# A change to a kernel

A Trainium2 kernel in raw Bass. Each change is traced through the code before it is run; then its result is given, and at the end why.

## The inputs

From the reference program:

~~~python
kernel_name = 'mk_flamingo_gated_d2_seqx_r8_64de3c'
~~~

The reference program's inputs, by name, type and shape:

~~~text
x: float32 [2, 256, 128]
ctx_1024: float32 [2, 512, 128]
g_xattn: float32 [2]
g_ffn: float32 [2]
L0_xattn_Wq: float32 [128, 128]
L0_xattn_bq: float32 [128]
L0_xattn_Wk: float32 [128, 128]
L0_xattn_bk: float32 [128]
L0_xattn_Wv: float32 [128, 128]
L0_xattn_bv: float32 [128]
L0_xattn_Wo: float32 [128, 128]
L0_xattn_bo: float32 [128]
L0_ffn_gate_w: float32 [8, 128]
L0_ffn_ln_w: float32 [128]
L0_ffn_ln_b: float32 [128]
L0_ffn_fc1s: float32 [8, 512, 128]
L0_ffn_b1s: float32 [8, 512]
L0_ffn_fc2s: float32 [8, 128, 512]
L0_ffn_b2s: float32 [8, 128]
L1_xattn_W_Q: float32 [128, 128]
L1_xattn_b_Q: float32 [128]
L1_xattn_W_K: float32 [128, 128]
L1_xattn_b_K: float32 [128]
L1_xattn_W_V: float32 [128, 128]
L1_xattn_b_V: float32 [128]
L1_xattn_W_O: float32 [128, 128]
L1_xattn_b_O: float32 [128]
L1_ffn_router_w: float32 [16, 128]
L1_ffn_gate_up_proj: float32 [16, 128, 256]
L1_ffn_down_proj: float32 [16, 128, 128]
L1_ffn_shared_gate_w: float32 [512, 128]
L1_ffn_shared_up_w: float32 [512, 128]
L1_ffn_shared_down_w: float32 [128, 512]
~~~

## The kernel

This version passes the check below. Parts that the changes do not touch are left out, as marked.

~~~python
from contextlib import ExitStack
import concourse.bass as bass
from concourse import mybir
P = 128
D = 128
NB = 2
SQ = 256
SK = 512
T = NB * SQ
NT = T // P
KC = SK // P
H = 16
DH = D // H
EPS = 1e-5
SCALE = DH ** -0.5
E0 = 8
CAP0 = T // E0
FF0 = 512
FC0 = FF0 // P
PR0 = E0 * CAP0 // P
E1 = 16
F1 = 128
WIN = 128
LAST = T - WIN
PLACES = T + WIN
WIDE = PLACES + WIN
PC1 = PLACES // P
MORE = T // WIN
SF = 512
SFC = SF // P
TERMS = [(i, j) for i in range(3) for j in range(3)]
NROW = len(TERMS) * DH
MROW = NROW
TERM_END = 64
GH = 4
NG = H // GH
UNITS = NB * NG
C_VEC = 0
V_BQ, V_BK, V_BV, V_LNW, V_LNB, V_BQ1, V_BK1, V_BV1 = range(8)
C_B1 = 8
C_GATE = C_B1 + E0 * FC0
C_ROUT = C_GATE + E0
C_END = C_ROUT + E1
K_ID = 0
K_HE = K_ID + P
K_HS = K_HE + H
K_RANK = K_HS + H
K_WSEL = K_RANK + E1
K_TRI = K_WSEL + PR0 * 3 * E0
K_IOTA = K_TRI + P
K_ONE = K_IOTA + CAP0
K_END = K_ONE + P
ALU = mybir.AluOpType
ACT = mybir.ActivationFunctionType
AX_X = mybir.AxisListType.X
# ... lines 56 to 58 left out
def build(nc, x, small, consts, selq, onerows, gates, rows, ctxT, w0, w1, fc1T, fc2, b2, shGU, shD, gateup, down, kscr, out):
    with ExitStack() as ctx:
        def sb(name, shape, dt=F32):
            return ctx.enter_context(nc.sbuf_tensor(name, shape, dt))
        def sem(name):
            return ctx.enter_context(nc.semaphore(name))
        bank = ctx.enter_context(nc.psum_tensor("bank", [P, 8, 512], F32))
# ... lines 66 to 72 left out
        w1_sb = sb("w1_sb", [P, 4, D])
# ... lines 74 to 76 left out
        shGU_sb = sb("shGU_sb", [P, 2, SF])
# ... lines 78 to 80 left out
        def vec(n):
            return small_sb[:, C_VEC + n:C_VEC + n + 1]
        arena = sb("arena", [P, 6 * NT * SK])
        def at(pos, n, pattern, dt=F32, **k):
            v = arena[:, pos:pos + n]
            return (v.bitcast(dt) if dt is not F32 else v).rearrange(pattern, **k)
        def view(n, pattern, **k):
            return at(n * NT * SK, NT * SK, pattern, **k)
        down_sb = view(0, "p (e d) -> p e d", e=E1)
        res_b = sb("res_b", [P, NT, D])
        res = [res_b, x_sb, res_b, x_sb]
        ln_in = [x_sb, res[0], res[1], res[2]]
        normed = [sb(f"normed{k}", [P, NT, D]) for k in range(2)] * 2
        normedT = [sb(f"normedT{k}", [P, NT, P]) for k in range(2)] * 2
# ... lines 95 to 98 left out
        tanhg = sb("tanhg", [P, 4])
# ... lines 100 to 108 left out
        xb_sb = sb("xb", [P, NT, D])
# ... lines 110 to 112 left out
        def late_view(at, n, pattern, dt=F32, **k):
            v = late[:, at:at + n]
            return (v.bitcast(dt) if dt is not F32 else v).rearrange(pattern, **k)
# ... lines 116 to 123 left out
        att = [sb("att", [P, NT, H, DH])] * 2
        attT = [sb("attT", [P, NT, P])] * 2
# ... lines 126 to 128 left out
        score = sb("score", [P, NT, E0])
# ... lines 130 to 184 left out
        sel1 = late_view(0, 1280, "p (i s) -> p i s", BF16, i=NT)
        sel1T = at(2 * GH * KC * SQ, PC1 * T, "p (c t) -> p c t", c=PC1)
        zT = late_view(1280, WIDE, "p s -> p s")
        sgate = va1_flat[:, 1792:2816].rearrange("p (k s) -> p k s", k=2)
# ... lines 189 to 194 left out
        iota_places = late_view(6912, PLACES, "p s -> p s")
        L = {n: sem("load_" + n) for n in ("x", "small", "const", "gates", "rows", "ctx", "selq", "w0", "w1", "fc1", "fc2",
                                           "b2", "sh", "gu", "down")}
        S = {n: sem(n) for n in (
            "half_set", "vchain", "gchain", "tanh_done", "consts_bf", "bvcol_set", "k0_ps", "v0_ps", "k0_sb", "va0_sb",
            "bias0_ps", "bias0_sb", "xb0", "xb1", "nT0_ps", "nT0_sb", "q0_ps", "q0_sb", "sc0_ps", "shift0", "probs0_sb",
            "p0T_ps", "p0T_sb", "pv0_ps", "att0", "attT0_ps", "attT0_sb", "o0_ps", "nT1_ps", "nT1_sb", "lg0_ps",
            "sh0", "ex0", "score_sb", "scT_ps", "chosenT_sb", "chosen_ps", "chosen_sb", "cum0_ps", "sel0_sb",
            "sel0T_ps", "sel0T_sb", "yn_sb", "yn_p1", "yn_r1", "yn_p2", "yn_p3", "score3_sb", "yT_ps", "yT_sb",
            "kept_ps", "kept_sb", "b2w_sb", "fc1_ps", "hid_sb", "hidg_sb", "fc2_ps", "moe0_sb", "sc_ps", "xg_sb",
            "k1_ps", "v1_ps", "bias1_ps", "k1_sb", "va1_zero", "va1_sb", "bias1_sb", "k3_sb", "kpack_zero", "qpack_zero", "kpack_in", "nT2_ps",
            "nT2_sb", "q1_ps", "q1_sb", "q3_sb", "ring_full", "ring_free", "minus_max_set", "mrow_ps", "mrow_sb", "mrow_in", "qp_ps", "qpack_sb", "kscr_out", "s1_ps",
            "probs1_sb", "pv1_ps", "outT1_sb", "attT1_ps", "attT1_sb", "o1_ps", "nT3_ps", "nT3_sb", "lg1_ps",
            "mx16_sb", "sig_e", "oh_sb", "cum1_ps", "sel1_sb", "zn_sb", "zn_p1", "zn_r1", "zn_p2", "zn_p3",
            "shg_ps", "shg_sb", "shh_sb", "shd_ps", "xs_sb", "sel1T_ps", "sel1T_sb", "zT_ps", "zT_sb", "gu_ps", "gate1_sb", "hid1_sb",
            "down_ps", "moe1T_sb", "moe1_ps", "moe1_sb", "iota_places_set", "count_ps", "starts_set", "general_set", "final_ps", "res3", "sigma_sb", "stored")}
        LN_MV = [sem(f"ln_meanvar{k}") for k in range(5)]
        LN_RS = [sem(f"ln_rstd{k}") for k in range(5)]
        RES = sem("residual")
        LN_N = sem("ln_normed")
        PACKB = [6, 2, 3, 4, 7]
        SELB = [2, 2, 3, 3, 7]
        FINB = [0, 1, 2, 3]
        SCB = [6, 7, 0, 1]
        block = ctx.enter_context(nc.Block())
        @block.sync
        def _(sp):
            sp.dma_start(x_sb[:], x).then_inc(L["x"], 16)
            sp.dma_start(const_sb[:], consts).then_inc(L["const"], 16)
            sp.dma_start(ctxT_sb[:], ctxT).then_inc(L["ctx"], 16)
            sp.dma_start(w0_sb[:], w0).then_inc(L["w0"], 16)
            sp.dma_start(w1_sb[:], w1).then_inc(L["w1"], 16)
            sp.dma_start(selq_bf[:], selq).then_inc(L["selq"], 16)
            sp.dma_start(fc1T_sb[:], fc1T).then_inc(L["fc1"], 16)
            sp.dma_start(fc2_sb[:], fc2).then_inc(L["fc2"], 16)
            sp.dma_start(shGU_sb[:], shGU).then_inc(L["sh"], 16)
            sp.dma_start(shD_sb[:], shD).then_inc(L["sh"], 16)
            sp.wait_ge(S["kpack_zero"], 1)
            sp.dma_start(kpack[MROW:MROW + 2, :, :], onerows).then_inc(S["kpack_in"], 16)
            sp.wait_ge(S["k3_sb"], 1)
            sp.dma_start(kscr, k3[:]).then_inc(S["kscr_out"], 16)
            sp.wait_ge(S["kscr_out"], 16)
            for n, (i, j) in enumerate(TERMS):
# ... lines 238 to 240 left out
            sp.dma_start(gateup_sb, gateup).then_inc(L["gu"], 16)
            for u in range(UNITS):
                b, g = divmod(u, NG)
                sp.wait_ge(S["mrow_sb"], u + 1)
                for part in range(2):
                    sp.dma_start(qpack[MROW + part:MROW + part + 1, g * GH:(g + 1) * GH, b * SQ:(b + 1) * SQ],
                                 mrow[part * GH:(part + 1) * GH, u % 2, :]).then_inc(S["mrow_in"], 16)
            sp.wait_ge(S["pv1_ps"], UNITS)
            sp.dma_start(down_sb, down).then_inc(L["down"], 16)
            for i in range(NT):
                sp.wait_ge(S["res3"], i + 1)
                sp.dma_start(out[:, i, :], res[3][:, i, :]).then_inc(S["stored"], 16)
            sp.wait_ge(S["stored"], 16 * NT)
        @block.gpsimd
        def _(pool):
# ... lines 256 to 262 left out
            def ln_rstd(k, i):
                pool.wait_ge(LN_MV[k], i + 1)
                pool.tensor_scalar(rstd[:, k, i:i + 1], meanvar[:, k, i, 1:2], EPS, None, ALU.add)\
                    .then_inc(S["gchain"], 1)
                gc[0] += 1
                pool.wait_ge(S["gchain"], gc[0])
                pool.tensor_tensor(rstd[:, k, i:i + 1], rstd[:, k, i:i + 1], minus_half[:, i:i + 1], ALU.pow)\
                    .then_inc(LN_RS[k], 1)
            gc = [0]
            def link(ins):
                gc[0] += 1
                ins.then_inc(S["gchain"], 1)
                pool.wait_ge(S["gchain"], gc[0])
            def residual_bias(l, src):
                pool.wait_ge(S["tanh_done"], 1)
                pool.wait_ge(S[f"bias{l}_sb"], 1)
                link(pool.tensor_scalar(gbias[:, l, :], bias[:, l, :], tanhg[:, l:l + 1], None, ALU.mult))
                if l:
                    pool.wait_ge(RES, (1 + 1) * NT)
                for i in range(NT):
                    pool.tensor_tensor(xb_sb[:, i, :], src[:, i, :], gbias[:, l, :], ALU.add).then_inc(S[f"xb{l}"], 1)
            for i in range(NT):
                ln_rstd(0, i)
# ... lines 286 to 296 left out
            for i in range(NT):
                pool.wait_ge(LN_RS[4], i + 1)
                pool.tensor_scalar(yn[:, i, :], normed[1][:, i, :], meanvar[:, 4, i, 0:1], rstd[:, 4, i:i + 1],
                                   ALU.subtract, ALU.mult).then_inc(S["yn_sb"], 1)
            pool.wait_ge(S["yn_p1"], 1)
            pool.tensor_tensor(ynr[:], yn[:], yn3[:, 0, :, :], ALU.subtract).then_inc(S["yn_r1"], 1)
# ... lines 303 to 316 left out
            for i in range(NT):
                if i == 0:
                    link(pool.tensor_scalar(xg[:], normed[1][:], tanhg[:, 2:3], None, ALU.mult))
                pool.tensor_tensor(xg[:, i, :], xg[:, i, :], res[0][:, i, :], ALU.add).then_inc(S["xg_sb"], 1)
            pool.wait_ge(S["kept_sb"], 1)
            pool.wait_ge(L["b2"], 16)
# ... lines 323 to 332 left out
            for i in range(NT):
                ln_rstd(3, i)
            pool.wait_ge(S["s1_ps"], UNITS * GH)
            pool.iota(iota_places, [[1, PLACES]], base=0, channel_multiplier=0,
                      allow_small_or_imprecise_dtypes=True).then_inc(S["iota_places_set"], 1)
# ... lines 338 to 347 left out
        def _(pe):
            def mm(o, lhsT, rhs, start=True, stop=True, **k):
                return pe.matmul(o, lhsT, rhs, start=start, stop=stop, **k)
# ... lines 351 to 354 left out
            def transpose(o, src, n=P):
                return pe.transpose(o, src, ident[0:n, 0:n])
            pe.wait_ge(L["const"], 16)
            for i in range(NT):
                pe.wait_ge(LN_N, 0 * NT + i + 1)
                transpose(bank[:, 4 + i, 0:P], normed[0][:, i, :]).then_inc(S["nT0_ps"], 1)
            for i in range(NT):
                pe.wait_ge(S["nT0_sb"], i + 1)
                if i >= 2:
                    pe.wait_ge(S["q0_sb"], i - 1)
                mm(bank[:, 2 + i % 2, 0:P], w0_sb[:, 0, :], normedT[0][:, i, :]).then_inc(S["q0_ps"], 1)
            pe.wait_ge(S["k0_sb"], NB)
            for i in range(NT):
# ... lines 368 to 392 left out
            for i in range(NT):
                pe.wait_ge(S["att0"], i + 1)
                transpose(bank[:, i, 0:P], att[0][:, i, :, :]).then_inc(S["attT0_ps"], 1)
            for i in range(NT):
                pe.wait_ge(S["attT0_sb"], i + 1)
                mm(bank[:, 4 + i, 0:D], attT[0][:, i, :], w0_sb[:, 3, :]).then_inc(S["o0_ps"], 1)
            for i in range(NT):
                pe.wait_ge(LN_N, 1 * NT + i + 1)
                transpose(bank[:, i, 0:P], normed[1][:, i, :]).then_inc(S["nT1_ps"], 1)
            pe.wait_ge(L["small"], 16)
            for i in range(NT):
# ... lines 404 to 412 left out
            for b in range(NB):
                mm(bank[:, b, :], w1_sb[:, 1, :], ctxT_sb[:, b * SK:(b + 1) * SK]).then_inc(S["k1_ps"], 1)
            for c in range(NB * KC):
                mm(bank[:, 2 + c // KC, (c % KC) * P:(c % KC + 1) * P], ctxT_sb[:, c * P:(c + 1) * P],
                   w1_sb[:, 2, :]).then_inc(S["v1_ps"], 1)
            mm(bank[:, 6, 0:D], bvcol[:, 1, :], w1_sb[:, 3, :], stop=False)
            mm(bank[:, 6, 0:D], const_sb[0:1, K_ONE:K_ONE + P], rows_sb[0:1, 1, :], start=False).then_inc(S["bias1_ps"], 1)
# ... lines 420 to 424 left out
            def count_before(pb, mask, n):
                for i in range(NT):
                    for k in range(i):
                        mm(bank[:, pb, i * n:(i + 1) * n], ones_bf[:], mask[:, k, :], start=k == 0, stop=False)
                    ins = mm(bank[:, pb, i * n:(i + 1) * n], tri_bf[:], mask[:, i, :], start=i == 0)
                return ins
# ... lines 431 to 482 left out
            for i in range(NT):
                pe.wait_ge(LN_N, 2 * NT + i + 1)
                transpose(bank[:, 2 + i, 0:P], normed[2][:, i, :]).then_inc(S["nT2_ps"], 1)
            for i in range(NT):
                pe.wait_ge(S["nT2_sb"], i + 1)
                mm(bank[:, SCB[i], 0:P], w1_sb[:, 0, :], normedT[2][:, i, :]).then_inc(S["q1_ps"], 1)
            pe.wait_ge(S["q1_sb"], NT)
            pe.wait_ge(S["q3_sb"], 1)
            pe.wait_ge(L["selq"], 16)
            ring = [0]
            def next_ring():
                n = ring[0]
                ring[0] += 1
                before = [k for k in range(n) if RING_BANK[k] == RING_BANK[n]]
                if not before:
                    if RING_BANK[n] == PACKB[GH]:
                        pe.wait_ge(S["qpack_sb"], H)
                elif RING[before[-1]][0] == "max":
                    pe.wait_ge(S["mrow_sb"], RING[before[-1]][1] + 1)
                else:
                    pe.wait_ge(S["ring_free"], READ[before[-1]])
                return RING_BANK[n]
            def pack_q(h):
                if h >= GH:
                    pe.wait_ge(S["qpack_sb"], h)
                for part in range(3):
                    ins = mm(bank[0:NROW, PACKB[min(h, GH)], :], selq_bf[:, part, h, :], q3[:, part, :],
                             start=part == 0, stop=part == 2)
                ins.then_inc(S["qp_ps"], 1)
            def raw_scores(u, j, qt):
                b, g = divmod(u, NG)
                h = g * GH + j
                t0 = b * SQ + qt * P
                r = next_ring()
                mm(bank[:, r, :], qpack[:, h, t0:t0 + P], kpack[:, h, b * SK:(b + 1) * SK])\
                    .then_inc(S["ring_full"], 1)
            def max_rows(u):
                r = next_ring()
                pe.wait_ge(S["minus_max_set"], u + 1)
                for qt in range(2):
                    ins = pe.transpose(bank[0:2 * GH, r, :].bitcast(BF16)[:, qt * P:(qt + 1) * P],
                                       minus_max[:, u % 2, qt, :, :], ident_bf[:])
                ins.then_inc(S["mrow_ps"], 1)
            def scores(u, j):
# ... lines 527 to 529 left out
                if n >= 2:
                    pe.wait_ge(S["probs1_sb"], n - 1)
                if j == 0:
                    pe.wait_ge(S["mrow_in"], 32 * (u + 1))
# ... lines 534 to 538 left out
            def weighted(u, kc):
                b, g = divmod(u, NG)
                if kc == 0:
                    pe.wait_ge(S["probs1_sb"], (u + 1) * GH)
                    if u >= 1:
                        pe.wait_ge(S["outT1_sb"], u)
                for j in range(GH):
                    ins = mm(bank[32 * j:32 * j + 32, 6, 0:SQ], va1[:, b * KC + kc, g * GH + j, :],
                             probs1[:, (u % 2) * GH + j, kc, :], start=kc == 0, stop=kc == KC - 1)
                if kc == KC - 1:
                    ins.then_inc(S["pv1_ps"], 1)
            def out_rows(u):
                pe.wait_ge(S["outT1_sb"], u + 1)
                r = next_ring()
                for qt in range(2):
                    ins = transpose(bank[:, r, qt * P:(qt + 1) * P], outT1[:, u % 2, qt * P:(qt + 1) * P])
                ins.then_inc(S["ring_full"], 1)
            pack_q(0)
            pack_q(1)
            pe.wait_ge(S["kpack_in"], 16 * (len(TERMS) + 1))
            for s in range(UNITS + 5):
                for j in range(GH):
                    if s < min(UNITS, NG):
                        pe.wait_ge(S["qpack_sb"], s * GH + j + 1)
                    if s < UNITS:
                        raw_scores(s, j, 0)
                    if 0 <= s - 2 < UNITS:
                        scores(s - 2, j)
                    if s < UNITS:
                        raw_scores(s, j, 1)
                    if j == max_slot(s) and 0 <= s - 1 < UNITS:
                        max_rows(s - 1)
                    if j == 2 and 0 <= s - 4 < UNITS:
                        out_rows(s - 4)
                    if s * GH + j + 2 < H:
                        pack_q(s * GH + j + 2)
                    if 0 <= s - 3 < UNITS:
                        for kc in ((), (0,), (1, 2), (3,))[j]:
                            weighted(s - 3, kc)
            pe.wait_ge(S["ring_free"], READ[-1])
            for i in range(NT):
                transpose(bank[:, 2 + i, 0:P], att[1][:, i, :, :]).then_inc(S["attT1_ps"], 1)
            for i in range(NT):
                pe.wait_ge(S["attT1_sb"], i + 1)
                mm(bank[:, SCB[i], 0:D], attT[1][:, i, :], w1_sb[:, 3, :]).then_inc(S["o1_ps"], 1)
            for i in range(NT):
                pe.wait_ge(LN_N, 3 * NT + i + 1)
                transpose(bank[:, 2 + i, 0:P], normed[3][:, i, :]).then_inc(S["nT3_ps"], 1)
            for i in range(NT):
                pe.wait_ge(S["nT3_sb"], i + 1)
                mm(bank[:, 6, i * E1:(i + 1) * E1], normedT[3][:, i, :], small_sb[:, C_ROUT:C_ROUT + E1])\
                    .then_inc(S["lg1_ps"], 1)
            pe.wait_ge(L["sh"], 32)
            first = []
            def load_starts(n):
                pe.wait_ge(S["starts_set"], 1)
                for e in range(len(first), min(len(first) + n, E1)):
                    first.append(pe.value_load(starts_int[0:1, e:e + 1], min_val=0, max_val=PLACES))
            for f in range(SFC):
                if f >= 2:
                    pe.wait_ge(S["shh_sb"], f - 1)
                for k in range(2):
                    ins = mm(bank[:, 2 + 2 * (f % 2) + k, :], shGU_sb[:, k, f * P:(f + 1) * P], normedT[3][:])
                    if (f, k) == (0, 0):
                        pe.wait_ge(S["oh_sb"], 1)
                        for i in range(NT):
                            cnt = mm(bank[:, 6, NT * E1:(NT + 1) * E1], ones_bf[:], oh[:, i, :],
                                     start=i == 0, stop=i == NT - 1)
                        cnt.then_inc(S["count_ps"], 1)
                        count_before(7, oh, E1).then_inc(S["cum1_ps"], 1)
                ins.then_inc(S["shg_ps"], 1)
                if f:
                    load_starts((4, 3, 2)[f - 1])
            def no_window(at_bank):
                for w, n in ((0, T), (1, WIDE - T)):
                    mm(bank[:, at_bank + w, 0:n], zeros_bf[:], selq_bf[:].rearrange("p k h r -> p (k h r)")[:, 0:n])
            pe.wait_ge(S["shh_sb"], SFC - 1)
            for i in range(NT):
                pe.wait_ge(S["sel1_sb"], i + 1)
                for c in range(PC1):
                    ins = pe.transpose(bank[:, SELB[c], :].bitcast(BF16)[:, (c % 2) * T + i * P:(c % 2) * T + (i + 1) * P],
                                       sel1[:, i, c * P:(c + 1) * P], ident_bf[:])
                ins.then_inc(S["sel1T_ps"], 1)
            no_window(0)
# ... lines 623 to 636 left out
            def shared_down(i):
                for f in range(SFC):
                    ins = mm(bank[:, 6, i * P:(i + 1) * P], shh[:, f, i * P:(i + 1) * P], shD_sb[:, f, :],
                             start=f == 0, stop=f == SFC - 1)
                return ins
# ... lines 642 to 646 left out
            def gate_up(e, at):
                for k, o in ((0, gate_ps), (1, up_ps)):
                    ins = mm(o[:, bass.ds(at, WIN)], gateup_sb[:, e, k * F1:(k + 1) * F1], zT[:, bass.ds(at, WIN)])
                return ins
            def project(e, at):
                return mm(down_ps[:, bass.ds(at, WIN)], down_sb[:, e, :], hid1[:, bass.ds(at, WIN)])
            def general(one):
                for e in range(E1):
                    for k in range(MORE):
                        n = e * MORE + k
                        one(e, pe.value_load(general_int[0:1, n:n + 1], min_val=0, max_val=PLACES))
# ... lines 658 to 665 left out
            gate_up(E1 - 1, first[E1 - 1]).then_inc(S["gu_ps"], 1)
            pe.wait_ge(L["sh"], 32)
            pe.wait_ge(S["sel1T_sb"], PC1)
            no_window(2)
# ... lines 670 to 691 left out
        def _(act):
            act.wait_ge(L["gates"], 16)
            act.activation(tanhg[:], gates_sb[:], ACT.Tanh).then_inc(S["tanh_done"], 1)
            def copies(ps, sbs, dst, src):
                for i in range(NT):
                    act.wait_ge(S[ps], i + 1)
                    act.copy(dst(i), src(i)).then_inc(S[sbs], 1)
            act.wait_ge(L["small"], 16)
            copies("nT0_ps", "nT0_sb", lambda i: normedT[0][:, i, :], lambda i: bank[:, 4 + i, 0:P])
# ... lines 701 to 703 left out
            for i in range(NT):
                act.wait_ge(S["shift0"], i + 1)
                act.activation(probs0[:, i, :], shifted[:, i, :], ACT.Exp, scale=SCALE).then_inc(S["probs0_sb"], 1)
                if i == 0:
                    act.wait_ge(S["bias0_ps"], 1)
                    act.copy(bias[:, 0, :], bank[:, 0, 0:D]).then_inc(S["bias0_sb"], 1)
            copies("p0T_ps", "p0T_sb", lambda i: probs0T[:, i, :], lambda i: bank[:, i, :])
            copies("attT0_ps", "attT0_sb", lambda i: attT[0][:, i, :], lambda i: bank[:, i, 0:P])
# ... lines 712 to 723 left out
            act.wait_ge(S["bias1_ps"], 1)
            act.copy(bias[:, 1, :], bank[:, 6, 0:D]).then_inc(S["bias1_sb"], 1)
            act.wait_ge(S["yn_sb"], NT)
            act.copy(yn3[:, 0, :, :], yn[:]).then_inc(S["yn_p1"], 1)
            act.wait_ge(S["yn_r1"], 1)
            act.copy(yn3[:, 1, :, :], ynr[:]).then_inc(S["yn_p2"], 1)
            act.wait_ge(S["sel0T_ps"], NT)
            for c in range(PR0):
                act.copy(sel0T[:, c, :], bank[:, c, 0:T // 2].bitcast(BF16)).then_inc(S["sel0T_sb"], 1)
            for c in range(PR0):
                act.wait_ge(S["hid_sb"], c + 1)
                act.activation(hidg[:, c, :, :, :], hid[:, c, :, :, :], ACT.Gelu_apprx_tanh).then_inc(S["hidg_sb"], 1)
            copies("nT2_ps", "nT2_sb", lambda i: normedT[2][:, i, :], lambda i: bank[:, 2 + i, 0:P])
            for i in range(NT):
                act.wait_ge(S["q1_ps"], i + 1)
                act.activation(q1[:, i * P:(i + 1) * P], bank[:, SCB[i], 0:P], ACT.Identity, bias=vec(V_BQ1))\
                    .then_inc(S["q1_sb"], 1)
            act.wait_ge(S["qpack_zero"], 1)
            def pack(h):
                act.wait_ge(S["qp_ps"], h + 1)
                act.copy(qpack[0:NROW, h, :], bank[0:NROW, PACKB[min(h, GH)], :]).then_inc(S["qpack_sb"], 1)
            act.activation(sig[:, 0, :], gates_sb[:], ACT.Exp)
            pack(0)
            pack(1)
            for s in range(UNITS + 5):
                for j in range(GH):
                    if j == 0 and 0 <= s - 4 < UNITS:
                        u = s - 4
                        act.wait_ge(S["pv1_ps"], u + 1)
                        if u >= 2:
                            act.wait_ge(S["ring_full"], OUT_ITEM[u - 2])
                        act.copy(outT1[:, u % 2, :], bank[:, 6, 0:SQ]).then_inc(S["outT1_sb"], 1)
                    if 0 <= s - 2 < UNITS:
                        n = (s - 2) * GH + j
                        act.wait_ge(S["s1_ps"], n + 1)
                        if s - 2 >= 2:
                            act.wait_ge(S["pv1_ps"], s - 3)
                        act.activation(probs1[:, n % (2 * GH), :, :],
                                       bank[:, 2 + 2 * (n % 2):4 + 2 * (n % 2), :], ACT.Exp, scale=SCALE)\
                            .then_inc(S["probs1_sb"], 1)
                    if j == max_slot(s) and 0 <= s - 1 < UNITS:
                        u = s - 1
                        act.wait_ge(S["mrow_ps"], u + 1)
                        if u >= 2:
                            act.wait_ge(S["mrow_in"], 32 * (u - 1))
                        act.copy(mrow[:, u % 2, :], bank[0:2 * GH, RING_BANK[RING.index(("max", u))], :].bitcast(BF16)[:, 0:SQ]).then_inc(S["mrow_sb"], 1)
                    if s * GH + j + 2 < H:
                        pack(s * GH + j + 2)
            copies("attT1_ps", "attT1_sb", lambda i: attT[1][:, i, :], lambda i: bank[:, 2 + i, 0:P])
            copies("nT3_ps", "nT3_sb", lambda i: normedT[3][:, i, :], lambda i: bank[:, 2 + i, 0:P])
            act.wait_ge(S["mx16_sb"], 1)
            act.activation(sig[:, 0, :], mx16[:], ACT.Exp, scale=-1.0).then_inc(S["sig_e"], 1)
            for f in range(SFC):
                act.wait_ge(S["shg_ps"], f + 1)
                if f >= 2:
                    act.wait_ge(S["shh_sb"], f - 1)
                act.activation(sgate[:, f % 2, :], bank[:, 2 + 2 * (f % 2), :], ACT.Silu).then_inc(S["shg_sb"], 1)
                if f == 0:
                    act.wait_ge(S["zn_sb"], NT)
                    act.copy(zn3[:, 0, :, :], zn[:]).then_inc(S["zn_p1"], 1)
                if f == 1:
                    act.wait_ge(S["zn_r1"], 1)
                    act.copy(zn3[:, 1, :, :], znr[:]).then_inc(S["zn_p2"], 1)
            act.wait_ge(S["sel1T_ps"], NT)
            for c in reversed(range(PC1)):
                act.copy(sel1T[:, c, :], bank[:, SELB[c], :].bitcast(BF16)[:, (c % 2) * T:(c % 2 + 1) * T])\
                    .then_inc(S["sel1T_sb"], 1)
            for w, n in ((0, T), (1, PLACES - T)):
                act.wait_ge(S["zT_ps"], w + 1)
                act.copy(zT[:, w * T:w * T + n], bank[:, 6 + w, 0:n]).then_inc(S["zT_sb"], 1)
            act.wait_ge(S["gu_ps"], 1)
            act.activation(gate1, bank[:, 0:2, :].rearrange("p b n -> p (b n)")[:, 0:WIDE], ACT.Silu)\
                .then_inc(S["gate1_sb"], 1)
            act.wait_ge(S["down_ps"], 1)
            act.copy(moe1T, bank[:, 2:4, :].rearrange("p b n -> p (b n)")[:, 0:PLACES]).then_inc(S["moe1T_sb"], 1)
            act.wait_ge(S["moe1_ps"], 1)
            act.copy(moe1, bank[:, 4:6, :].rearrange("p b n -> p (b n)")[:, 0:PLACES]).then_inc(S["moe1_sb"], 1)
        @block.vector
        def _(dve):
            chain = [0]
            def link(ins):
                chain[0] += 1
                ins.then_inc(S["vchain"], 1)
                dve.wait_ge(S["vchain"], chain[0])
            def ln_stats(k, i, src):
                link(dve.bn_stats(stats[:, k, i, :], src))
                dve.bn_aggr(meanvar[:, k, i, :], stats[:, k, i, :]).then_inc(LN_MV[k], 1)
            def ln_apply(k, i):
                dve.wait_ge(LN_RS[k], i + 1)
                dve.tensor_scalar(normed[k][:, i, :], ln_in[k][:, i, :], meanvar[:, k, i, 0:1], rstd[:, k, i:i + 1],
                                  ALU.subtract, ALU.mult).then_inc(LN_N, 1)
            dve.wait_ge(L["x"], 16)
            for i in range(NT):
# ... lines 817 to 834 left out
            def masked_v(b):
                dve.wait_ge(S["v0_ps"], (b + 1) * KC)
                for c in range(b * KC, (b + 1) * KC):
                    dve.tensor_tensor(va0[:, c, :, 0:DH],
                                      bank[:, 2 + b, (c % KC) * P:(c % KC + 1) * P].rearrange("p (h d) -> p h d", d=DH),
                                      hs.unsqueeze(2).to_broadcast([P, H, DH]), ALU.mult).then_inc(S["va0_sb"], 1)
            for i in range(NT):
                dve.wait_ge(S["sc0_ps"], i + 1)
# ... lines 843 to 853 left out
            for i in range(NT):
# ... lines 855 to 857 left out
                dve.tensor_tensor(att[0][:, i, :, :], pv[:, :, 0:DH],
                                  rden0[:, i, :].unsqueeze(2).to_broadcast([P, H, DH]), ALU.mult).then_inc(S["att0"], 1)
            for i in range(NT):
                dve.wait_ge(S["o0_ps"], i + 1)
                dve.wait_ge(S["xb0"], i + 1)
                dve.scalar_tensor_tensor(out=res[0][:, i, :], in0=bank[:, 4 + i, 0:D], scalar=tanhg[:, 0:1],
                                         in1=xb_sb[:, i, :], op0=ALU.mult, op1=ALU.add).then_inc(RES, 1)
                dve.wait_ge(RES, 0 * NT + i + 1)
                ln_stats(1, i, res[0][:, i, :])
            for i in range(NT):
                ln_apply(1, i)
            for i in range(NT):
                dve.wait_ge(LN_N, 1 * NT + i + 1)
                ln_stats(4, i, normed[1][:, i, :])
            dve.wait_ge(S["lg0_ps"], NT)
# ... lines 873 to 899 left out
            dve.wait_ge(S["yT_ps"], 1)
            dve.tensor_scalar(yT[:], bank[:, 4, :], vec(V_LNW), vec(V_LNB), ALU.mult, ALU.add).then_inc(S["yT_sb"], 1)
            dve.wait_ge(S["kept_ps"], 1)
            link(dve.tensor_tensor(keptp[:], bank[:, 5, 0:PR0 * 3 * E0].rearrange("p (c k) -> p c k", k=3 * E0),
                                   const_sb[:, K_WSEL:K_WSEL + PR0 * 3 * E0].rearrange("p (c k) -> p c k", k=3 * E0),
                                   ALU.mult))
            dve.tensor_reduce(kept[:], keptp[:], AX_X, ALU.add).then_inc(S["kept_sb"], 1)
            for c in range(PR0):
                dve.wait_ge(S["fc1_ps"], c + 1)
                dve.tensor_tensor(
                    hid[:, c, :, :, :].rearrange("p u f s -> p (u f) s"),
                    bank[:, SCB[c], :].rearrange("p (k s) -> p k s", s=CAP0),
                    small_sb[:, C_B1 + 2 * FC0 * c:C_B1 + 2 * FC0 * (c + 1)].unsqueeze(2)
                    .to_broadcast([P, 2 * FC0, CAP0]), ALU.add).then_inc(S["hid_sb"], 1)
            for c in range(PR0):
                dve.wait_ge(S["fc2_ps"], c + 1)
                dve.wait_ge(S["b2w_sb"], c + 1)
                dve.scalar_tensor_tensor(out=moe0[:, c, :], in0=bank[:, 2 + c, 0:D], scalar=kept[:, c:c + 1],
                                         in1=b2w[:, c, :], op0=ALU.mult, op1=ALU.add).then_inc(S["moe0_sb"], 1)
            for i in range(NT):
                dve.wait_ge(S["sc_ps"], i + 1)
                dve.wait_ge(S["xg_sb"], i + 1)
                dve.scalar_tensor_tensor(out=res[1][:, i, :], in0=bank[:, SCB[i], 0:D], scalar=tanhg[:, 2:3],
                                         in1=xg[:, i, :], op0=ALU.mult, op1=ALU.add).then_inc(RES, 1)
                dve.wait_ge(RES, 1 * NT + i + 1)
                ln_stats(2, i, res[1][:, i, :])
            for i in range(NT):
                ln_apply(2, i)
            dve.wait_ge(S["q1_sb"], NT)
            link(dve.tensor_copy(q3[:, 0, :], q1[:]))
            link(dve.tensor_tensor(q1r[:], q1[:], q3[:, 0, :], ALU.subtract))
            link(dve.tensor_copy(q3[:, 1, :], q1r[:]))
            dve.tensor_tensor(q3[:, 2, :], q1r[:], q3[:, 1, :], ALU.subtract).then_inc(S["q3_sb"], 1)
            high_at = {}
            def unit_max(u):
                b, g = divmod(u, NG)
                return mx1[:, b * 2:b * 2 + 2, g * GH:(g + 1) * GH]
            def max_high(u):
                dve.wait_ge(S["ring_free"], MAXED[u])
                if u >= 2:
                    dve.wait_ge(S["mrow_ps"], u - 1)
                dve.tensor_scalar(minus_max[:, u % 2, :, 0, :], unit_max(u), -1.0, None, ALU.mult).then_inc(S["vchain"], 1)
                chain[0] += 1
                high_at[u] = chain[0]
            def max_low(u):
                dve.wait_ge(S["vchain"], high_at[u])
                dve.scalar_tensor_tensor(out=minus_max[:, u % 2, :, 1, :], in0=unit_max(u), scalar=-1.0,
                                         in1=minus_max[:, u % 2, :, 0, :], op0=ALU.mult, op1=ALU.subtract)\
                    .then_inc(S["minus_max_set"], 1)
            for n, item in enumerate(RING):
                if item[0] == "max":
                    continue
                dve.wait_ge(S["ring_full"], READ[n])
                r = RING_BANK[n]
                if item[0] == "score":
                    _, u, j, qt = item
                    b, g = divmod(u, NG)
                    dve.tensor_reduce(mx1[:, b * 2 + qt, g * GH + j:g * GH + j + 1], bank[:, r, :], AX_X, ALU.max)\
                        .then_inc(S["ring_free"], 1)
                    if j == 0 and u >= 1:
                        (max_low if qt else max_high)(u - 1)
                    if (u, j, qt) == (UNITS - 1, GH - 1, 1):
                        max_high(u)
                        max_low(u)
                else:
                    u = item[1]
                    b, g = divmod(u, NG)
                    o = bank[:, r, 0:2 * P].rearrange("p (t h d) -> p t h d", t=2, d=32)
                    rd = rden1[:, b * 2:b * 2 + 2, g * GH:(g + 1) * GH]
                    link(dve.reciprocal(rd.unsqueeze(3), o[:, :, :, DH:DH + 1]))
                    dve.tensor_tensor(att[1][:, b * 2:b * 2 + 2, g * GH:(g + 1) * GH, :], o[:, :, :, 0:DH],
                                      rd.unsqueeze(3).to_broadcast([P, 2, GH, DH]), ALU.mult)\
                        .then_inc(S["ring_free"], 1)
            for i in range(NT):
                dve.wait_ge(S["o1_ps"], i + 1)
                dve.wait_ge(S["xb1"], i + 1)
                dve.scalar_tensor_tensor(out=res[2][:, i, :], in0=bank[:, SCB[i], 0:D], scalar=tanhg[:, 1:2],
                                         in1=xb_sb[:, i, :], op0=ALU.mult, op1=ALU.add).then_inc(RES, 1)
                dve.wait_ge(RES, 2 * NT + i + 1)
                ln_stats(3, i, res[2][:, i, :])
            for i in range(NT):
                ln_apply(3, i)
            dve.wait_ge(S["lg1_ps"], NT)
            lg1 = bank[:, 6, 0:NT * E1].rearrange("p (i e) -> p i e", e=E1)
            rank = const_sb[:, K_RANK:K_RANK + E1].unsqueeze(1).to_broadcast([P, NT, E1])
            dve.tensor_reduce(mx16[:], lg1, AX_X, ALU.max).then_inc(S["mx16_sb"], 1)
            dve.wait_ge(S["mx16_sb"], 1)
            link(dve.tensor_tensor(eq16[:], lg1, mx16[:].unsqueeze(2).to_broadcast([P, NT, E1]), ALU.is_equal))
            link(dve.tensor_tensor(eq16[:], eq16[:], rank, ALU.mult))
            link(dve.tensor_reduce(kmax[:], eq16[:], AX_X, ALU.max))
            dve.tensor_tensor(oh[:], eq16[:], kmax[:].unsqueeze(2).to_broadcast([P, NT, E1]), ALU.is_equal)\
                .then_inc(S["oh_sb"], 1)
            dve.wait_ge(S["sig_e"], 1)
            link(dve.tensor_scalar(sig[:, 1, :], sig[:, 0, :], 1.0, None, ALU.add))
            dve.reciprocal(sig[:, 2, :], sig[:, 1, :]).then_inc(S["sigma_sb"], 1)
            def shared_hidden(f):
                dve.wait_ge(S["shg_sb"], f + 1)
                dve.tensor_tensor(shh[:, f, :], bank[:, 3 + 2 * (f % 2), :], sgate[:, f % 2, :], ALU.mult)\
                    .then_inc(S["shh_sb"], 1)
            dve.wait_ge(S["count_ps"], 1)
            link(dve.tensor_copy(count[:], bank[:, 6, NT * E1:(NT + 1) * E1]))
            link(dve.tensor_tensor_scan(upto[:], const_sb[:, K_ONE:K_ONE + E1], count[:], 0.0, ALU.mult, ALU.add))
            link(dve.tensor_tensor(start[:], upto[:], count[:], ALU.subtract))
            link(dve.tensor_scalar(start_moved[:], start[:], float(LAST), float(WIN), ALU.is_gt, ALU.mult))
            link(dve.tensor_tensor(start[:], start[:], start_moved[:], ALU.add))
            dve.tensor_copy(starts_int[:], start[0:1, :]).then_inc(S["starts_set"], 1)
            dve.wait_ge(S["cum1_ps"], 1)
            link(dve.tensor_tensor(placed[:], bank[:, 7, 0:NT * E1].rearrange("p (i e) -> p i e", e=E1),
                                   start[:].unsqueeze(1).to_broadcast([P, NT, E1]), ALU.add))
            link(dve.tensor_tensor(placed[:], placed[:], oh[:], ALU.mult))
            link(dve.tensor_reduce(place[:], placed[:], AX_X, ALU.add))
            shared_hidden(0)
            shared_hidden(1)
# ... lines 1013 to 1018 left out
            link(dve.tensor_tensor(last_start[:], start[:], count[:], ALU.add))
            link(dve.tensor_scalar(last_start[:], last_start[:], float(-WIN), None, ALU.add))
            for k in range(MORE):
                link(dve.scalar_tensor_tensor(out=clipped[:], in0=start[0:1, :], scalar=float(k * WIN),
                                              in1=last_start[0:1, :], op0=ALU.add, op1=ALU.min))
                link(dve.tensor_tensor(general_int[0:1, k:E1 * MORE:MORE], clipped[:], start[0:1, :], ALU.max))
            link(dve.tensor_reduce(most[:], count[0:1, :], AX_X, ALU.max))
            dve.tensor_copy(most_int[:], most[:]).then_inc(S["general_set"], 1)
            dve.wait_ge(S["gate1_sb"], 1)
            dve.tensor_tensor(hid1, bank[:, 4:6, :].rearrange("p b n -> p (b n)")[:, 0:WIDE], gate1, ALU.mult)\
                .then_inc(S["hid1_sb"], 1)
            dve.wait_ge(S["shd_ps"], 1)
            for i in range(NT):
                dve.scalar_tensor_tensor(out=xs[:, i, :], in0=bank[:, 6, i * P:(i + 1) * P], scalar=tanhg[:, 3:4],
                                         in1=res[2][:, i, :], op0=ALU.mult, op1=ALU.add).then_inc(S["xs_sb"], 1)
            for i in range(NT):
                dve.wait_ge(S["final_ps"], i + 1)
                dve.wait_ge(S["xs_sb"], i + 1)
                dve.scalar_tensor_tensor(out=res[3][:, i, :], in0=bank[:, FINB[i], 0:D], scalar=tanhg[:, 3:4],
                                         in1=xs[:, i, :], op0=ALU.mult, op1=ALU.add).then_inc(S["res3"], 1)
def max_slot(s):
    return 1 if s < UNITS else 0
def ring_items():
    items = []
    for s in range(UNITS + 5):
        for j in range(GH):
            if s < UNITS:
                items += [("score", s, j, 0), ("score", s, j, 1)]
            if j == max_slot(s) and 0 <= s - 1 < UNITS:
                items.append(("max", s - 1))
            if j == 2 and 0 <= s - 4 < UNITS:
                items.append(("out", s - 4))
    return items
RING = ring_items()
PACKING = RING.index(("score", (H - 2) // GH, (H - 2) % GH, 0))
RING_BANK = [n % 2 if n < PACKING else (7, 0, 1)[(n - PACKING) % 3] for n in range(len(RING))]
READ = [sum(it[0] != "max" for it in RING[:n + 1]) for n in range(len(RING))]
MAXED = [READ[RING.index(("score", u, GH - 1, 1))] for u in range(UNITS)]
OUT_ITEM = [READ[RING.index(("out", u))] for u in range(UNITS)]
def kernel(**a):
    import numpy as np
    import concourse.bacc as bacc
    from concourse.bass_utils import run_bass_kernel_spmd as run
    a = {k: np.asarray(v) for k, v in a.items()}
    f32 = np.float32
    tiles = a["x"].reshape(NT, P, D).transpose(1, 0, 2)
    col = lambda n: a[n].reshape(D, 1)
    small = np.concatenate(
        [col("L0_xattn_bq"), col("L0_xattn_bk"), col("L0_xattn_bv"), col("L0_ffn_ln_w"), col("L0_ffn_ln_b"),
         col("L1_xattn_b_Q"), col("L1_xattn_b_K"), col("L1_xattn_b_V"),
         a["L0_ffn_b1s"].reshape(E0 * FC0, P).T, a["L0_ffn_gate_w"].T, a["L1_ffn_router_w"].T], axis=1)
    p = np.arange(P)
    heads = np.arange(H)
    wsel = np.zeros((P, PR0, 3, E0), f32)
    for c in range(PR0):
        for u in range(2):
            wsel[u * CAP0:(u + 1) * CAP0, c, :, 2 * c + u] = 1
    consts = np.concatenate(
        [np.eye(P, dtype=f32), (p[:, None] // DH == heads).astype(f32), (p[:, None] % H == heads).astype(f32),
         np.tile(np.arange(E1, 0, -1, dtype=f32), (P, 1)), wsel.reshape(P, -1),
         (p[:, None] < p[None, :]).astype(f32), np.tile(np.arange(1, CAP0 + 1, dtype=f32), (P, 1)),
# ... lines 1080 to 1086 left out
    arrays = {
        "x": tiles, "small": small, "consts": consts, "selq": selq, "onerows": np.ones((2, H, NB * SK), mybir.dt.np(BF16)),
        "gates": np.tile(np.concatenate([a["g_xattn"], a["g_ffn"]]), (P, 1)),
# ... lines 1090 to 1103 left out
    for name, v in arrays.items():
        feed[f"in_{name}"] = np.ascontiguousarray(v)
        aps[name] = nc.dram_tensor(f"in_{name}", v.shape, mybir.dt.from_np(v.dtype), kind="ExternalInput").ap()
    kscr = nc.dram_tensor("k_parts", (P, 3, NB * SK), BF16).ap()
    out = nc.dram_tensor("out", (P, NT, D), F32, kind="ExternalOutput").ap()
# ... lines 1109 to 1113 left out
~~~

## The check

Each version is built for the chip and then run in the instruction-level simulator with its race detector on. The run must end, and the outputs must be finite and agree with the reference within bounds. A version can fail by a data race, a semaphore race, a deadlock, NaN or inf, wrong values, a read of memory that it has not written, or a refusal by the build. The simulator fills memory that was never written with NaN and refuses most reads of bytes that still belong to an earlier tile. The race detector takes semaphore waits and drains, with what follows from them, as order. Queue order serves between TensorE's matmuls and transposes, except in the row-tile case below; on another engine it does not order a compute instruction's write after an earlier compute instruction's read, whatever the distance. It also counts as data races, when nothing orders them, two engines on one PSUM bank and 32-partition quadrant, reads included; two matmuls from different row tiles of one tiling mode into one bank and quadrant; and two Pool instructions in which different Q7 cores both read or both write the same 16 partitions, the cores being counted from each operand's start partition. A wait on an engine's compute instruction covers its earlier compute instructions. Most reads of SBUF or PSUM bytes last written under another tensor's name are refused, padding included.

## Change 1, to the kernel above

~~~diff
--- before.py
+++ after.py
@@ -213,6 +213,8 @@
         RES = sem("residual")
         LN_N = sem("ln_normed")
         PACKB = [6, 2, 3, 4, 7]
+        TAILT = [1, 7]
+        TAILO = [0, 6]
         SELB = [2, 2, 3, 3, 7]
         FINB = [0, 1, 2, 3]
         SCB = [6, 7, 0, 1]
@@ -575,15 +577,36 @@
                     if 0 <= s - 3 < UNITS:
                         for kc in ((), (0,), (1, 2), (3,))[j]:
                             weighted(s - 3, kc)
+                    if (s, j) == FIRST_ATT:
+                        pe.wait_ge(S["ring_free"], READ[SPARE_FROM])
+                        for i in range(2):
+                            transpose(bank[:, 1, i * P:(i + 1) * P], att[1][:, i, :, :]).then_inc(S["attT1_ps"], 1)
+                    if (s, j) == FIRST_OUT:
+                        pe.wait_ge(S["attT1_sb"], 2)
+                        for i in range(2):
+                            mm(bank[:, 1, (2 + i) * P:(3 + i) * P], attT[1][:, i, :], w1_sb[:, 3, :]).then_inc(S["o1_ps"], 1)
+                    if (s, j) == FIRST_NORM:
+                        for i in range(2):
+                            pe.wait_ge(LN_N, 3 * NT + i + 1)
+                            transpose(bank[:, 1, i * P:(i + 1) * P], normed[3][:, i, :]).then_inc(S["nT3_ps"], 1)
             pe.wait_ge(S["ring_free"], READ[-1])
-            for i in range(NT):
-                transpose(bank[:, 2 + i, 0:P], att[1][:, i, :, :]).then_inc(S["attT1_ps"], 1)
-            for i in range(NT):
+            pe.wait_ge(S["nT3_sb"], 2)
+            for i in (2, 3):
+                transpose(bank[:, TAILT[i - 2], 0:P], att[1][:, i, :, :]).then_inc(S["attT1_ps"], 1)
+            for i in (2, 3):
                 pe.wait_ge(S["attT1_sb"], i + 1)
-                mm(bank[:, SCB[i], 0:D], attT[1][:, i, :], w1_sb[:, 3, :]).then_inc(S["o1_ps"], 1)
-            for i in range(NT):
+                mm(bank[:, TAILO[i - 2], 0:D], attT[1][:, i, :], w1_sb[:, 3, :]).then_inc(S["o1_ps"], 1)
+            def shared_gate_up(f, k, tokens):
+                return mm(bank[:, 2 + 2 * (f % 2) + k, tokens], shGU_sb[:, k, f * P:(f + 1) * P],
+                          normedT[3][:].rearrange("p i t -> p (i t)")[:, tokens])
+            pe.wait_ge(L["sh"], 32)
+            pe.wait_ge(S["probs1_sb"], UNITS * GH)
+            for f in range(2):
+                for k in range(2):
+                    shared_gate_up(f, k, slice(0, SQ))
+            for i in (2, 3):
                 pe.wait_ge(LN_N, 3 * NT + i + 1)
-                transpose(bank[:, 2 + i, 0:P], normed[3][:, i, :]).then_inc(S["nT3_ps"], 1)
+                transpose(bank[:, TAILT[i - 2], 0:P], normed[3][:, i, :]).then_inc(S["nT3_ps"], 1)
             for i in range(NT):
                 pe.wait_ge(S["nT3_sb"], i + 1)
                 mm(bank[:, 6, i * E1:(i + 1) * E1], normedT[3][:, i, :], small_sb[:, C_ROUT:C_ROUT + E1])\
@@ -598,7 +621,7 @@
                 if f >= 2:
                     pe.wait_ge(S["shh_sb"], f - 1)
                 for k in range(2):
-                    ins = mm(bank[:, 2 + 2 * (f % 2) + k, :], shGU_sb[:, k, f * P:(f + 1) * P], normedT[3][:])
+                    ins = shared_gate_up(f, k, slice(SQ if f < 2 else 0, T))
                     if (f, k) == (0, 0):
                         pe.wait_ge(S["oh_sb"], 1)
                         for i in range(NT):
@@ -769,8 +792,20 @@
                         act.copy(mrow[:, u % 2, :], bank[0:2 * GH, RING_BANK[RING.index(("max", u))], :].bitcast(BF16)[:, 0:SQ]).then_inc(S["mrow_sb"], 1)
                     if s * GH + j + 2 < H:
                         pack(s * GH + j + 2)
-            copies("attT1_ps", "attT1_sb", lambda i: attT[1][:, i, :], lambda i: bank[:, 2 + i, 0:P])
-            copies("nT3_ps", "nT3_sb", lambda i: normedT[3][:, i, :], lambda i: bank[:, 2 + i, 0:P])
+                    if (s, j) == FIRST_ATT:
+                        act.wait_ge(S["attT1_ps"], 2)
+                        act.copy(attT[1][:, 0:2, :].rearrange("p i t -> p (i t)"), bank[:, 1, 0:SQ])\
+                            .then_inc(S["attT1_sb"], 2)
+                    if (s, j) == FIRST_NORM:
+                        act.wait_ge(S["nT3_ps"], 2)
+                        act.copy(normedT[3][:, 0:2, :].rearrange("p i t -> p (i t)"), bank[:, 1, 0:SQ])\
+                            .then_inc(S["nT3_sb"], 2)
+            for i in (2, 3):
+                act.wait_ge(S["attT1_ps"], i + 1)
+                act.copy(attT[1][:, i, :], bank[:, TAILT[i - 2], 0:P]).then_inc(S["attT1_sb"], 1)
+            for i in (2, 3):
+                act.wait_ge(S["nT3_ps"], i + 1)
+                act.copy(normedT[3][:, i, :], bank[:, TAILT[i - 2], 0:P]).then_inc(S["nT3_sb"], 1)
             act.wait_ge(S["mx16_sb"], 1)
             act.activation(sig[:, 0, :], mx16[:], ACT.Exp, scale=-1.0).then_inc(S["sig_e"], 1)
             for f in range(SFC):
@@ -930,6 +965,14 @@
             link(dve.tensor_tensor(q1r[:], q1[:], q3[:, 0, :], ALU.subtract))
             link(dve.tensor_copy(q3[:, 1, :], q1r[:]))
             dve.tensor_tensor(q3[:, 2, :], q1r[:], q3[:, 1, :], ALU.subtract).then_inc(S["q3_sb"], 1)
+            def residual3(i):
+                dve.wait_ge(S["o1_ps"], max(i + 1, 2))
+                dve.wait_ge(S["xb1"], i + 1)
+                o = bank[:, 1, (2 + i) * P:(3 + i) * P] if i < 2 else bank[:, TAILO[i - 2], 0:D]
+                dve.scalar_tensor_tensor(out=res[2][:, i, :], in0=o, scalar=tanhg[:, 1:2],
+                                         in1=xb_sb[:, i, :], op0=ALU.mult, op1=ALU.add).then_inc(RES, 1)
+                dve.wait_ge(RES, 2 * NT + i + 1)
+                ln_stats(3, i, res[2][:, i, :])
             high_at = {}
             def unit_max(u):
                 b, g = divmod(u, NG)
@@ -970,14 +1013,15 @@
                     dve.tensor_tensor(att[1][:, b * 2:b * 2 + 2, g * GH:(g + 1) * GH, :], o[:, :, :, 0:DH],
                                       rd.unsqueeze(3).to_broadcast([P, 2, GH, DH]), ALU.mult)\
                         .then_inc(S["ring_free"], 1)
-            for i in range(NT):
-                dve.wait_ge(S["o1_ps"], i + 1)
-                dve.wait_ge(S["xb1"], i + 1)
-                dve.scalar_tensor_tensor(out=res[2][:, i, :], in0=bank[:, SCB[i], 0:D], scalar=tanhg[:, 1:2],
-                                         in1=xb_sb[:, i, :], op0=ALU.mult, op1=ALU.add).then_inc(RES, 1)
-                dve.wait_ge(RES, 2 * NT + i + 1)
-                ln_stats(3, i, res[2][:, i, :])
-            for i in range(NT):
+                    if u == NG:
+                        for i in range(2):
+                            residual3(i)
+                    if u == NG + 1:
+                        for i in range(2):
+                            ln_apply(3, i)
+            for i in (2, 3):
+                residual3(i)
+            for i in (2, 3):
                 ln_apply(3, i)
             dve.wait_ge(S["lg1_ps"], NT)
             lg1 = bank[:, 6, 0:NT * E1].rearrange("p (i e) -> p i e", e=E1)
@@ -1052,6 +1096,10 @@
 RING = ring_items()
 PACKING = RING.index(("score", (H - 2) // GH, (H - 2) % GH, 0))
 RING_BANK = [n % 2 if n < PACKING else (7, 0, 1)[(n - PACKING) % 3] for n in range(len(RING))]
+LAST_SCORE = RING.index(("score", UNITS - 1, GH - 1, 1))
+SPARE_FROM = max(n for n in range(LAST_SCORE + 1) if RING_BANK[n] == 1)
+RING_BANK[LAST_SCORE + 1:] = [(7, 0)[n % 2] for n in range(len(RING) - LAST_SCORE - 1)]
+FIRST_ATT, FIRST_OUT, FIRST_NORM = (UNITS, 1), (UNITS, 3), (UNITS + 1, 3)
 READ = [sum(it[0] != "max" for it in RING[:n + 1]) for n in range(len(RING))]
 MAXED = [READ[RING.index(("score", u, GH - 1, 1))] for u in range(UNITS)]
 OUT_ITEM = [READ[RING.index(("out", u))] for u in range(UNITS)]
~~~

### Trace

1. Hunks in order.
- Constants: TAILT = banks 1, 7; TAILO = banks 0, 6.
- PE, in the loop: at (8,1) att tiles 0,1 are transposed into bank 1 columns 0:256; at (8,3) their out-projection goes to bank 1 columns 256:512; at (9,3) normed[3] tiles 0,1 are transposed into bank 1 columns 0:256. Tail: tiles 2,3 use TAILT and TAILO; half of the shared gate/up for f<2 goes early into banks 2-5.
- PE: the later shared gate/up writes columns 256:512 for f<2, all columns for f>=2.
- ACT: copies out of bank 1 at (8,1) and (9,3), increment 2; tail copies for tiles 2,3.
- DVE: `residual3` defined; reads bank 1, 0 or 6.
- DVE: `residual3(0,1)` after item ("out",4), `ln_apply(3, 0..1)` after ("out",5); tiles 2,3 after the loop.
- Ring constants: LAST_SCORE, SPARE_FROM, ring banks after the last score, the three trigger points.

2. Ring numbers. UNITS=8, NG=4, GH=4. Items per s: s=0 has 8 (0-7); s=1..3 have 9 (8-16, 17-25, 26-34); s=4..7 have 10 (35-44, 45-54, 55-64, 65-74). In s=7: 65,66 scores, 67,68 scores, 69 max 6, 70,71 scores, 72 out 3, 73,74 scores. LAST_SCORE=74. PACKING is score (3,2,0): 26,27, 28,29, max at 30, so 31. Banks from 31 are (7,0,1)[(n-31)%3]: 72 gives 41%3=2, bank 1; 73 bank 7; 74 bank 0. SPARE_FROM=72, which is ("out",3). The rest: 75 max 7 on bank 7, 76 out 4 on bank 0, 77 out 5 on bank 7, 78 out 6 on bank 0, 79 out 7 on bank 7. READ[72]=73-7=66, READ[74]=68, READ[76..79]=69..72. Bank 1 leaves the ring after item 72.

3. FIRST_ATT at (8,1). Are att tiles 0,1 complete and bank 1 free? Units 0-3 are b=0 and write `att[1][:, 0:2, ...]`; the last is out 3. `pe.wait_ge(S["ring_free"], READ[SPARE_FROM])` is 66, raised by the DVE multiply of out 3, which also is the last read of bank 1. Both questions close on that line. ACT waits `attT1_ps` 2 before reading the bank, so it does not overlap the second transpose. attT's earlier readers are the layer-0 `o0_ps` matmuls, long covered through RES and LN_N. The increment of 2 on a compute instruction: the Trainium skill's page "Trainium Kernel Development and Optimization" says compute semaphores step by 1 and does not state a refusal of 2; this stays a small build risk.

4. FIRST_OUT at (8,3). `pe.wait_ge(S["attT1_sb"], 2)` orders the matmuls after ACT's read of bank 1. Each is a single start/stop matmul, so no accumulation group is broken. DVE `residual3(0)` waits `o1_ps` max(1,2)=2, so both matmuls are done before DVE touches bank 1.

5. Deadlock around (8,3)? DVE blocks after item 76 (issued at PE (8,2)) until `o1_ps` 2. PE between: `weighted(5,3)` at (8,3), scores(6,3) with `probs1_sb`, and `attT1_sb`, all from ACT. ACT at s=8 waits on `pv1_ps` 5, `ring_full`, `s1_ps`, `mrow_ps` 8, `attT1_ps` 2, all raised by PE earlier, and on `mrow_in` 192, raised by SP's DMAs of `mrow` for units 0-5. `max_rows(7)` at (8,0) needs `minus_max_set` 8, raised by DVE at item 74. No cycle. `xb1` comes from Pool's `residual_bias(1, ...)`, which waits RES 8, met before the ring; its call line is left out.

6. FIRST_NORM at (9,3). LN_N stands at 12 after layer 2. DVE runs `ln_apply(3,0)`, `ln_apply(3,1)` after item 77, giving 13 and 14. Item 77 is issued at PE (9,2): `out_rows(5)` waits `outT1_sb` 6 and `next_ring` waits `mrow_sb` 8 for item 75 on bank 7. `ln_apply` waits LN_RS[3], from Pool `ln_rstd(3, i)`, which waits LN_MV[3], raised in `residual3`. Pool's later `s1_ps` wait follows that loop, so it blocks nothing. Does the transpose into bank 1 race DVE's reads in `residual3(0,1)`? LN_N 13 comes from a later DVE instruction, which covers both. normed[3] aliases normed[1], whose Pool reader `xg` was covered by `xg_sb`. normedT[3] aliases normedT[1], read by PE in layer 0; `nT3_ps` 2 covers it. res[2] aliases res[0], read by Pool before `xg_sb` 4, and DVE waited on that. RES reaches 9, 10 in order.

7. Bank 0 and 7 in the ring tail. Item 76 waits READ[74]=68, item 78 waits READ[76]=69, item 79 waits READ[77]=70; item 75 waits READ[73]=67. Every reuse has its wait through `next_ring`. ACT's max read uses `RING_BANK[RING.index(("max", u))]`, evaluated after the rewrite, so bank 7.

8. Tail transposes. `ring_free` 72 covers out 7, so att tiles 2,3 are written and banks 0, 7 are free of DVE. `pe.wait_ge(S["nT3_sb"], 2)` frees bank 1 of ACT. `attT1_ps` goes 3, 4 on separate banks; ACT waits i+1 = 3, 4, and `attT1_sb` goes 2 to 3, 4. Out-projection to bank 0 and bank 6: bank 6's last reader is the `outT1` copy for u=7, waited by `out_rows(7)` as `outT1_sb` 8. DVE waits `o1_ps` 3, 4.

9. Early shared gate/up. Banks 2-5 were last read by the Exp activations; `probs1_sb` 32 covers them. `L["sh"]` 32 covers both loads. normedT[3] columns 0:256 are covered by `nT3_sb` 2; ACT's later writes to tiles 2,3 are other SBUF bytes. The second half writes columns 256:512 with start set. The Trainium skill's page "PSUM — Partial Sum Buffer" states that this clears the bank's written-bits but leaves data, still readable by ScalarE and VectorE; nothing accumulates onto columns 0:256. Readers wait `shg_ps` f+1 and `shg_sb`, later than both halves. For f=2,3 `slice(0, T)` rewrites the full bank after `shh_sb` f-1. The rhs shapes are [128,256] and [128,512], within one bank.

10. normed transposes for tiles 2,3 into banks 1, 7. ACT's attT reads there were waited as `attT1_sb` 3, 4 before the out-projection. LN_N 15, 16 follow. `nT3_ps` 3, 4 and `nT3_sb` 3, 4 match. The `lg1` matmuls into bank 6 against DVE's `residual3(3)` read: PE has already waited LN_N 15, raised by `ln_apply(3,2)`, issued after `residual3(3)`. For i=0 the wait `nT3_sb` 1 is met only by the single jump to 2, and PE has already waited 2.

11. Later users of banks 1, 7, 0. `count_before(7, ...)` and `no_window(0)` follow the PE wait `nT3_sb` 4, covering ACT's reads of banks 1 and 7; bank 0's DVE read is covered by LN_N 15. The removed blocks' waits (`attT1_ps`, `attT1_sb`, `o1_ps`, `xb1`, `nT3_ps`, LN_N, RES) all reappear with totals 4.

12. Weighing. No fault was found in the printed lines. The riskiest new access is the (9,3) transpose into bank 1 while DVE reads the projection there, closed by `pe.wait_ge(LN_N, 3 * NT + i + 1)`. Residual risks: the increment of 2, the half-bank reads after a second start, and omitted lines (Pool order, aliased views, scores). The version is expected to pass.

Verdict before the run: it passes the check (chance of passing: 77 in 100).

### Result

The version passed the check.

## Why change 1 passed

A near version failed with a data race:

~~~text
PsumBankConflict: PSUM bank conflict (core 0): DVE READ(bank) and the earlier PE WRITE(bank) both use PSUM bank 1, partitions 0-31, and nothing orders them: the earlier instruction is PE instruction #584 and engine DVE is only synchronized with PE instructions through #583.
Prior Instruction I-1120 :  PE Matmult out=[dt.float32@bank_set+896:[[4096, 128], [1, 128]]] in=[dt.float32@w1_sb_set+384:[[512, 128], [1, 128]], dt.float32@attT_set+128:[[512, 128], [1, 128]]] start_tensor_calc=True stop_tensor_calc=True tile_size=(128, 128) tile_position=(0, 0)  update:S[o1_ps]++1
[cut]
~~~

From that version to this one:

~~~diff
--- before.py
+++ after.py
@@ -967,5 +967,5 @@
             dve.tensor_tensor(q3[:, 2, :], q1r[:], q3[:, 1, :], ALU.subtract).then_inc(S["q3_sb"], 1)
             def residual3(i):
-                dve.wait_ge(S["o1_ps"], i + 1)
+                dve.wait_ge(S["o1_ps"], max(i + 1, 2))
                 dve.wait_ge(S["xb1"], i + 1)
                 o = bank[:, 1, (2 + i) * P:(3 + i) * P] if i < 2 else bank[:, TAILO[i - 2], 0:D]
~~~

The tightest place is bank 1, where both out-projections of tiles 0 and 1 land: `mm(bank[:, 1, (2 + i) * P:(3 + i) * P], attT[1][:, i, :], w1_sb[:, 3, :])`, columns 256:384 and 384:512. `residual3(0)` reads only the first range, but the rule is per bank and 32-partition quadrant, not per address. The check states it, and the Trainium skill's page "PSUM — Partial Sum Buffer" reports that two engines collide on one bank and quadrant even at disjoint columns.

`dve.wait_ge(S["o1_ps"], max(i + 1, 2))` holds DVE until both matmuls finish. The near version waited `i + 1`, which is 1 for tile 0. Its message names I-1120, the second matmul: output offset 896 = 512 + 384 is bank 1 column 384, `attT_set+128` is tile 1, and `w1_sb_set+384` is `w1_sb[:, 3, :]`. DVE was synchronized through #583, likely the first matmul. The DVE instruction is cut from the message; it is likely the `scalar_tensor_tensor` of `residual3(0)`.

In the original kernel `i + 1` sufficed because `SCB` gave each tile its own bank; tiles 2 and 3 keep that through `TAILO`. By that page the overlap can corrupt reads on a chip (not run).

The trace in hindsight. Step 4 decided it: it read the `o1_ps` wait as 2 and tied it to both matmuls into bank 1. Step 12 ranked the (9,3) transpose as riskiest; the near version failed at the access of step 4 instead.

The pass settles, for the build and simulator only, the increment of 2 (step 3) and the half-bank reads after a second start (step 9). The skill page cited in step 3 gives compute increments as 1, and the build accepted 2; chip behaviour is not run. Step 5 rested on left-out lines (`scores`, the call of `residual_bias(1, ...)`), step 6 on the left-out layer-0 readers of normedT[1].

To carry over. When a change moves per-tile matmul outputs from separate PSUM banks into column ranges of one bank, check that the reader's first wait counts every matmul still writing that bank, not only the one for its own tile.
